# A change to a kernel

A Trainium2 kernel in raw Bass. Each change is traced through the code before it is run; then its result is given, and at the end why.

## The inputs

From the reference program:

~~~python
kernel_name = 'mk_adj_resnorm_d2_adj_r2_6ed1b0'
~~~

The reference program's inputs, by name, type and shape:

~~~text
x: float32 [8, 1024, 128]
adj: int32 [1024, 1024]
L0_gnn_W: float32 [128, 128]
L0_gnn_a: float32 [256, 1]
L1_gnn_wq: float32 [128, 128]
L1_gnn_bq: float32 [128]
L1_gnn_wk: float32 [128, 128]
L1_gnn_bk: float32 [128]
L1_gnn_wv: float32 [128, 128]
L1_gnn_bv: float32 [128]
L1_gnn_wo: float32 [128, 128]
L1_gnn_bo: float32 [128]
~~~

## The kernel

This version passes the check below. Parts that the changes do not touch are left out, as marked.

~~~python
import concourse.bass as bass
from concourse import mybir
from contextlib import ExitStack
F32 = mybir.dt.float32
BF16 = mybir.dt.bfloat16
F8 = mybir.dt.float8e4
F32R = mybir.dt.float32r
I32 = mybir.dt.int32
ACT = mybir.ActivationFunctionType
ALU = mybir.AluOpType
AX = mybir.AxisListType
B, N, F = 8, 1024, 128
H, D = 4, 32
P = 128
T = N // P
HALF = 512
NH = N // HALF
U = H * T
SQ = 32
EPS = 1e-5
SLOPE = 0.2
MASKED = -1e30
TURN = 12
B1_AT = TURN + U - 2 * T
S_BUF, P_BUF = 2, 3
GROUP = 4
G = U // GROUP
H_JOBS = [(0, 3), (3, 6), (6, 8)]
A_JOBS = 2 + len(H_JOBS) + NH + 1
LN_LINKS = 5
S12_LIMIT = 32.0
SUM_LIMIT = 2.0 ** -60
class Chain:
    def __init__(self, engine, sem, start):
        self.engine, self.sem, self.at = engine, sem, start
    def __call__(self, instruction):
        instruction.then_inc(self.sem, 1)
        self.at = self.at + 1
        self.engine.wait_ge(self.sem, self.at)
class Steps:
    def __init__(self, names):
        self.before, self.total = {}, 0
        for name in names.split():
            name, _, dmas = name.partition("*")
            self.before[name] = self.total
            self.total += 16 * int(dmas) if dmas else 1
PREP0 = Steps("x_in*1 xT xT_out h h_out s2 s2_out")
NORM = " stats aggr eps pow norm store*1"
TILE0 = Steps("in*2 xT xT_out s1 s1_out z lrelu bias e max neg exp pT pT_out agg rec y" + NORM)
PREP1 = Steps("x_in*1 xT xT_out k k_out v v_out")
HEAD = Steps("s e max some neg exp pT pT_out agg least rec rec_some o")
TILE1 = Steps("in*2 xT xT_out q q_out bias " + " ".join(f"head{h}_{n}" for h in range(H) for n in HEAD.before)
              + " oT oT_out proj y bo" + NORM)
BATCH_STEPS = PREP0.total + T * TILE0.total + PREP1.total + T * TILE1.total
def build(nc, x, adj, W, a, wq, bq, wk, bk, wv, bv, wo, bo, ident_in, out):
    ctx = ExitStack()
    with ctx:
        def sb(name, shape, dt):
            return ctx.enter_context(nc.sbuf_tensor(name, shape, dt))
        def sem(name):
            return ctx.enter_context(nc.semaphore(name))
# ... lines 62 to 88 left out
        y0 = sb("y0", [P, T, F], F32)
        rec0 = sb("rec0", [P, T], F32)
        x1 = sb("x1", [P, T, F], F32)
# ... lines 92 to 106 left out
        num = sb("num", [P, N], F32)
# ... lines 108 to 110 left out
        y1 = sb("y1", [P, T, F], F32)
        y1_flat = y1[:, :, :].rearrange("p t c -> p (t c)")
        stats = sb("stats", [P, 2, T, 6], F32)
        lnw = sb("lnw", [P, 2, 6, T], F32)
        pool_wait = sb("pool_wait", [P, T], F32)
        half_neg = sb("half_neg", [P, T], F32)
        s12_max = sb("s12_max", [P, T, 2], F32)
# ... lines 118 to 122 left out
        ps_s = [ctx.enter_context(nc.psum_tensor(f"ps_s{i}", [P, N], F32)) for i in range(2)]
        ps_o = [ctx.enter_context(nc.psum_tensor(f"ps_o{i}", [P, HALF], F32)) for i in range(2)]
        ps_ac = ctx.enter_context(nc.psum_tensor("ps_ac", [P, HALF], F32))
        ps_b = ctx.enter_context(nc.psum_tensor("ps_b", [P, HALF], F32))
# ... lines 127 to 143 left out
        x1_ready = sem("x1_ready")
# ... lines 145 to 155 left out
        o_den = sem("o_den")
        den_used = sem("den_used")
        o_evac = sem("o_evac")
        oT_ready = sem("oT_ready")
# ... lines 160 to 162 left out
        out_ready = sem("out_ready")
# ... lines 164 to 172 left out
        out_v = out.rearrange("b (p t) f -> b p t f", t=T)
# ... lines 174 to 179 left out
        def unit(b, k):
            return b * U + k + 1
        def y1_count(b, j=0):
            return 1 + 2 * b + j
        def tile0(b, t):
            return 1 + b * BATCH_STEPS + PREP0.total + t * TILE0.total
        def prep1(b):
            return tile0(b, T)
        def tile1(b, t):
            return prep1(b) + PREP1.total + t * TILE1.total
        @block.sync
        def _(sync):
# ... lines 192 to 202 left out
            for t in range(T):
                nc.sync.dma_start(adj_in[:, t, :], adj_v[:, t, :]).then_inc(adj_loaded[t], 16)
            def held(count):
                return count if isinstance(count, int) else sync.snap(count)
            def load_x(b):
                rows = x_v[held(b)]
                sync.wait_ge(x_lonely, held(T * b))
                nc.sync.dma_start(xnat[:, :, :], rows).then_inc(x_loaded, 16)
            def stack(b, h, wait_scores=True):
                rows = slice(h * D, (h + 1) * D)
                parts, used = held(2 * NH * (b + 1)), held(unit(b - 1, T * (h + 1) - 1))
                if h == 0:
                    sync.wait_ge(qk_lo, parts)
                if wait_scores:
                    sync.wait_ge(s_ready, used)
                for r in range(4):
                    at = slice(r * D, (r + 1) * D)
                    nc.sync.dma_start(q_st[at, h, :].bitcast(F32), qk[rows, r % 2, :].bitcast(F32)).then_inc(stacked[h], 16)
                    nc.sync.dma_start(k_st[at, h, :].bitcast(F32), qk[rows, 2 + r // 2, :].bitcast(F32)).then_inc(stacked[h], 16)
            def store(b):
                rows, ready = out_v[held(b)], held(b + 1)
                sync.wait_ge(out_ready, ready)
                nc.sync.dma_start(rows, y1[:, :, :]).then_inc(out_stored, 16)
            def body(b, more_x, more_b):
                if more_b:
                    for h in range(H):
                        stack(b + 1, h)
                if more_x:
                    load_x(b + 3)
                store(b)
            def general_path():
                adj_t = adj.rearrange("(p t) m -> p t m", t=T)
                with sync.Fori(0, B) as b:
                    xb, ob = x_v[b], out_v[b]
                    sync.wait_ge(turn, 1 + b * BATCH_STEPS)
                    nc.sync.dma_start(xnat[:, :, :], xb).then_inc(turn, 16)
                    with sync.Fori(0, T) as t:
# ... lines 240 to 242 left out
                        sync.wait_ge(turn, tile0(b, t) + TILE0.before["store"])
                        nc.sync.dma_start(out_v[b, :, t, :], g_y).then_inc(turn, 16)
                    sync.wait_ge(turn, prep1(b))
                    nc.sync.dma_start(xnat[:, :, :], ob).then_inc(turn, 16)
                    with sync.Fori(0, T) as t:
                        sync.wait_ge(turn, tile1(b, t))
                        nc.sync.dma_start(g_adj, adj_t[:, t, :]).then_inc(turn, 16)
                        nc.sync.dma_start(g_x, out_v[b, :, t, :]).then_inc(turn, 16)
                        sync.wait_ge(turn, tile1(b, t) + TILE1.before["store"])
                        nc.sync.dma_start(out_v[b, :, t, :], g_y).then_inc(turn, 16)
                sync.wait_ge(turn, 1 + B * BATCH_STEPS)
            load_x(1)
# ... lines 255 to 268 left out
        def _(pe):
            mm, tr = nc.tensor.matmul, nc.tensor.transpose
            def setup():
                pe.wait_ge(loaded, 16 * 11)
                for i in range(4):
                    tr(ps_b[:, i * P:(i + 1) * P], w_nat[:, i, :], ident[:, :])
                last = tr(ps_ac[:, 0:P], w_nat[:, 4, :], ident[:, :])
                last.then_inc(set_pe, 1)
                pe.wait_ge(set_act, 2)
                mm(ps_ac[:, 0:2], w_t[:, 0, :], a12[:, :], start=True, stop=True).then_inc(set_pe, 1)
            def setup_masks():
                pe.wait_ge(set_dve, 2 + T)
                for mt in range(T):
                    bank = ps_s[mt % 2][:, (mt // 2 % 2) * HALF:(mt // 2 % 2 + 1) * HALF].bitcast(BF16)
                    if mt >= 4:
                        pe.wait_ge(set_act, 2 + mt - 3)
                    for nt in range(T):
                        last = tr(bank[:, nt * P:(nt + 1) * P], adj01[:, nt, mt:N:T], ident16[:, :])
                    last.then_inc(set_pe, 1)
            def setup_degrees():
                pe.wait_ge(set_act, 2 + T)
                for c in range(NH):
                    for mt in range(T):
                        mm(ps_s[0][:, c * HALF:(c + 1) * HALF], ones16[:, :],
                           mask01[:, mt, c * HALF:(c + 1) * HALF], start=mt == 0, stop=mt == T - 1)
                for nt in range(T):
                    for mt in range(T):
                        last = mm(ps_s[1][:, nt:nt + 1], mask01[:, mt, nt * P:(nt + 1) * P],
                                  ones16[:, 0:1], start=mt == 0, stop=mt == T - 1)
                last.then_inc(set_pe, 1)
            def a_start(b, j, c_before):
                if j:
                    pe.wait_ge(a_evac, A_JOBS * b + j)
                elif c_before is not None:
                    pe.wait_ge(y1_evac, y1_count(c_before))
            def a_transpose(b, j, c_before):
                a_start(b, j, c_before)
                if j == 0:
                    pe.wait_ge(x_loaded, 16 * (b + 1))
                for i in range(4):
                    last = tr(ps_ac[:, i * P:(i + 1) * P], xnat[:, 4 * j + i, :], ident[:, :])
                last.then_inc(a_job, 1)
            def a_h(b, j):
                a_start(b, 2 + j, None)
                for i, t in enumerate(range(*H_JOBS[j])):
                    last = mm(ps_ac[:, i * (F + 2):(i + 1) * (F + 2)], xT[:, t * P:(t + 1) * P],
                              w_aug[:, :], start=True, stop=True)
                last.then_inc(a_job, 1)
            def a_s1(b, c):
                a_start(b, 2 + len(H_JOBS) + c, None)
                for i in range(4):
                    last = tr(ps_ac[:, i * P:(i + 1) * P], s12[:, 4 * c + i, 0:1].to_broadcast([P, P]), ident[:, :])
                last.then_inc(a_job, 1)
            def a_mean(b):
                a_start(b, A_JOBS - 1, None)
                pe.wait_ge(hsum_ready, b + 1)
                mm(ps_ac[:, 0:F], mean_of[:, :], hsum[:, :], start=True, stop=True).then_inc(a_job, 1)
            def b1_half(b, i, bank_free):
# ... lines 327 to 329 left out
                if i == 0:
                    pe.wait_ge(p0_ready, T * (b + 1))
                    if bank_free is not None:
                        pe.wait_ge(v_evac, bank_free)
                elif nt == lo and half == 0:
                    pe.wait_ge(y0_evac, len(H_JOBS) * b + j)
                for t in range(half * T // 2, (half + 1) * T // 2):
                    last = mm(ps_b[:, (nt - lo) * (F + 1):(nt - lo + 1) * (F + 1)], p0[:, t, nt * P:(nt + 1) * P],
                              haug[:, t, :], start=t == 0, stop=t == T - 1)
                if nt == hi - 1 and half == 1:
                    last.then_inc(y0_job, 1)
            def b_x1T(b, j, y0_free):
                if j == 0:
                    pe.wait_ge(x1_ready, b + 1)
                    pe.wait_ge(y0_evac, y0_free)
                else:
                    pe.wait_ge(x1T_evac, 2 * b + j)
                for i in range(4):
                    last = tr(ps_b[:, i * P:(i + 1) * P], x1[:, 4 * j + i, :], ident[:, :])
                last.then_inc(b_job, 1)
            def b_qk(b, j):
                if j == 0:
                    pe.wait_ge(x1T_evac, 2 * (b + 1))
                else:
                    pe.wait_ge(qk_lo, 4 * b + j)
                mm(ps_b[:, :], w_t[:, 1 + j // NH, :], x1T[:, (j % NH) * HALF:(j % NH + 1) * HALF],
                   start=True, stop=True).then_inc(b_job, 1)
            def b_v(b, j):
                if j == 0:
                    pe.wait_ge(qk_lo, 4 * (b + 1))
                else:
                    pe.wait_ge(v_evac, 2 * b + j)
                for i in range(4):
                    t = 4 * j + i
                    last = mm(ps_b[:, i * P:(i + 1) * P], x1T[:, t * P:(t + 1) * P], w_t[:, 3, :],
                              start=True, stop=True)
                last.then_inc(b_job, 1)
# ... lines 367 to 380 left out
            def values(b, k):
                h, pair, g = k // T, k % GROUP, k // GROUP
                if k % T == 0:
                    pe.wait_ge(v_ready, H * b + h + 1)
                if pair == 0 and not (isinstance(b, int) and b == 0 and g < 2):
                    pe.wait_ge(o_evac, G * b + g - 1)
                pe.wait_ge(p_ready, unit(b, k))
                for i in range(2):
                    for part in (p_hi, p_lo):
                        last = mm(ps_o[g % 2][:, :], vaug[:, h, 2 * pair + i, :],
                                  part[:, k % P_BUF, i * HALF:(i + 1) * HALF],
                                  start=pair == 0 and i == 0 and part is p_hi,
                                  stop=pair == GROUP - 1 and i == 1 and part is p_lo)
                last.then_inc(pv_done, 1)
            def c_project(b, j, a_before):
                if j == 0:
                    pe.wait_ge(oT_ready, b + 1)
                    pe.wait_ge(a_evac, a_before)
                else:
                    pe.wait_ge(y1_evac, y1_count(b, j))
                for i in range(4):
                    t = 4 * j + i
                    last = mm(ps_ac[:, i * P:(i + 1) * P], oT[:, t * P:(t + 1) * P], w_t[:, 4, :],
                              start=True, stop=True)
                last.then_inc(c_job, 1)
            def body(b, now, stage_a, stage_b, after):
                first = isinstance(b, int) and b < 0
                for s in range(TURN, TURN + U):
                    k = s + 2
                    if now and k < U:
                        scores(b, k)
                    elif after and k >= U:
                        scores(b + 1, k - U)
                    if stage_a:
                        if s in (12, 13):
                            a_transpose(b + 2, s - 12, None if first else b)
                        if s in (14, 15, 16):
                            a_h(b + 2, s - 14)
                        if s in (18, 19):
                            a_s1(b + 2, s - 18)
                        if s == 20:
                            a_mean(b + 2)
                        if s >= B1_AT:
                            b1_half(b + 2, s - B1_AT, 2 * (b + 2))
                    if stage_b:
                        if s in (17, 18):
                            b_x1T(b + 1, s - 17, len(H_JOBS) * (b + 2))
                        if 19 <= s < 23:
                            b_qk(b + 1, s - 19)
                        if s in (23, 24):
                            b_v(b + 1, s - 23)
                    if now and s in (36, 38):
                        c_project(b, (s - 36) // 2, A_JOBS * (b + 3) if stage_a else A_JOBS * B)
                    if now and s < U:
                        values(b, s)
                    elif after and s >= U:
                        values(b + 1, s - U)
            setup()
            pe.wait_ge(set_dve, 2)
            for j in range(2):
                a_transpose(0, j, None)
            for j in range(len(H_JOBS)):
                a_h(0, j)
            for c in range(NH):
                a_s1(0, c)
# ... lines 446 to 457 left out
            def g_x_prep(steps, base):
                pe.wait_ge(turn, base + steps.before["xT"])
                for t in range(T):
                    last = tr(ps_s[0][:, t * P:(t + 1) * P], xnat[:, t, :], ident[:, :])
                last.then_inc(turn, 1)
            def g_tile_start(steps, base):
                pe.wait_ge(turn, base + steps.before["xT"])
                tr(ps_b[:, 0:P], g_x, ident[:, :]).then_inc(turn, 1)
            def g_rows(base, steps, name, rhs, width):
                pe.wait_ge(turn, base + steps.before[name + "pT"])
                for m in range(T):
                    last = tr(ps_s[1][:, m * P:(m + 1) * P], g_p[:, m * P:(m + 1) * P], ident[:, :])
                last.then_inc(turn, 1)
                pe.wait_ge(turn, base + steps.before[name + "agg"])
                for m in range(T):
                    last = mm(ps_b[:, 0:width], g_pT[:, m * P:(m + 1) * P], rhs(m), start=m == 0, stop=m == T - 1)
                last.then_inc(turn, 1)
# ... lines 475 to 529 left out
        def _(act):
            def setup():
                act.wait_ge(set_pe, 1)
                nc.scalar.copy(w_t[:, 0:4, :], ps_b[:, :].rearrange("p (i o) -> p i o", o=P)).then_inc(set_act, 1)
                nc.scalar.copy(w_t[:, 4, :], ps_ac[:, 0:P]).then_inc(set_act, 1)
            def setup_masks():
                for mt in range(T):
                    bank = ps_s[mt % 2][:, (mt // 2 % 2) * HALF:(mt // 2 % 2 + 1) * HALF].bitcast(BF16)
                    act.wait_ge(set_pe, 2 + mt + 1)
                    nc.scalar.activation(mask01[:, mt, :], bank, ACT.Identity, saturate=False).then_inc(set_act, 1)
            def a_xT(b, j):
                act.wait_ge(a_job, A_JOBS * b + j + 1)
                nc.scalar.copy(xT[:, j * HALF:(j + 1) * HALF], ps_ac[:, :]).then_inc(a_evac, 1)
            def a_h(b, j):
                lo, hi = H_JOBS[j]
                act.wait_ge(a_job, A_JOBS * b + 2 + j + 1)
                if j == 0 and not (isinstance(b, int) and b == 0):
                    act.wait_ge(hsum_ready, b)
                    act.wait_ge(s12_chain, 2 * b)
                src = ps_ac[:, 0:(hi - lo) * (F + 2)].rearrange("p (t c) -> p t c", c=F + 2)
                nc.scalar.copy(haug[:, lo:hi, 0:F], src[:, :, 0:F])
                nc.scalar.copy(s12[:, lo:hi, :], src[:, :, F:F + 2]).then_inc(a_evac, 1)
            def a_exp(b):
                act.wait_ge(a_evac, A_JOBS * b + 2 + len(H_JOBS))
                if not (isinstance(b, int) and b == 0):
                    act.wait_ge(p0_raw, T * b)
                nc.scalar.activation(e_s2[:, :], s12[:, :, 1], ACT.Exp)
                nc.scalar.activation(e_s2s[:, :], s12[:, :, 1], ACT.Exp, scale=SLOPE).then_inc(e_ready, 1)
            def a_s1(b, c):
                act.wait_ge(a_job, A_JOBS * b + 2 + len(H_JOBS) + c + 1)
                nc.scalar.activation(e_s1[:, c * HALF:(c + 1) * HALF], ps_ac[:, :], ACT.Exp,
                                     scale=1.0 - SLOPE).then_inc(a_evac, 1)
            def a_mean(b):
                act.wait_ge(a_job, A_JOBS * (b + 1))
                nc.scalar.copy(hmean[:, :], ps_ac[:, 0:F]).then_inc(a_evac, 1)
            def b_x1T(b, j):
                act.wait_ge(b_job, 8 * b + j + 1)
                nc.scalar.copy(x1T[:, j * HALF:(j + 1) * HALF], ps_b[:, :]).then_inc(x1T_evac, 1)
            def b_qk(b, j):
                act.wait_ge(b_job, 8 * b + 2 + j + 1)
                if j == 0 and not (isinstance(b, int) and b == 0):
                    for h in range(H):
                        act.wait_ge(stacked[h], 16 * 8 * b)
                nc.scalar.activation(qk[:, 2 * (j // NH), (j % NH) * HALF:(j % NH + 1) * HALF], ps_b[:, :],
                                     ACT.Identity, bias=(bq_col, bk_col)[j // NH][:, :]).then_inc(qk_hi, 1)
            def b_v(b, h):
                act.wait_ge(v_evac, 2 * (b + 1))
                if not (isinstance(b, int) and b == 0):
                    act.wait_ge(pv_done, unit(b - 1, T * (h + 1) - 1))
                nc.scalar.copy(vaug[:, h, :, 0:D], v_nat[:, :, h * D:(h + 1) * D]).then_inc(v_hi, 1)
            def exp_unit(b, k):
                start = isinstance(b, int) and b == 0
                act.wait_ge(s_ready, unit(b, k))
                if not (start and k < 2):
                    act.wait_ge(p_ready, unit(b, k - 2))
                nc.scalar.activation(pr[:, k % 2, :], ps_s[k % S_BUF][:, :], ACT.Exp, scale=float(D) ** -0.5)
                if not (start and k < P_BUF):
                    act.wait_ge(pv_done, unit(b, k - (P_BUF if k >= U % P_BUF else U % P_BUF)))
                nc.scalar.activation(p_hi[:, k % P_BUF, :], ps_s[k % S_BUF][:, :], ACT.Exp,
                                     scale=float(D) ** -0.5).then_inc(p_hi_ready, 1)
            def group_out(b, g):
                h, c = g // NH, g % NH
                rows, cols = slice(h % 2 * 2 * D, (h % 2 + 1) * 2 * D), slice(c * HALF, (c + 1) * HALF)
                act.wait_ge(pv_done, unit(b, GROUP * (g + 1) - 1))
                if g % 4 == 0 and not (isinstance(b, int) and b == 0):
                    act.wait_ge(den_used, 2 * b - 1 + h // 2)
                nc.scalar.copy(low_den[rows, h // 2, cols], ps_o[g % 2][2 * D:4 * D, :]).then_inc(o_den, 1)
            def body(b, now, stage_a, stage_b, after):
                for s in range(TURN, TURN + U):
                    k = s + 1
                    if now and k < U:
                        exp_unit(b, k)
                    elif after and k >= U:
                        exp_unit(b + 1, k - U)
                    if s % GROUP == 0:
                        g = s // GROUP - 1
                        if now and g < G:
                            group_out(b, g)
                        elif after and g >= G:
                            group_out(b + 1, g - G)
                    if stage_a:
                        if s in (12, 13):
                            a_xT(b + 2, s - 12)
                        if s in (14, 15, 16):
                            a_h(b + 2, s - 14)
                        if s == 17:
                            a_exp(b + 2)
                        if s in (18, 19):
                            a_s1(b + 2, s - 18)
                        if s == 20:
                            a_mean(b + 2)
                    if stage_b:
                        if s in (17, 18):
                            b_x1T(b + 1, s - 17)
                        if 19 <= s < 23:
                            b_qk(b + 1, s - 19)
                        if s in (25, 26, 27):
                            b_v(b + 1, s - 25)
                        if s == 34:
                            b_v(b + 1, 3)
# ... lines 630 to 643 left out
            body(B - 1, True, False, False, False)
            def g_step(steps, base, name, dst, src, **bias):
                act.wait_ge(turn, base + steps.before[name])
                if bias:
                    nc.scalar.activation(dst, src, ACT.Identity, **bias).then_inc(turn, 1)
                else:
                    nc.scalar.copy(dst, src).then_inc(turn, 1)
            def g_exp(steps, base, name, scale):
                act.wait_ge(turn, base + steps.before[name + "exp"])
                nc.scalar.activation(g_p, g_e, ACT.Exp, bias=col[:, 1:2], scale=scale,
                                     accum_out=col[:, 2:3]).then_inc(turn, 1)
                g_step(steps, base, name + "pT_out", g_pT, ps_s[1][:, :])
# ... lines 656 to 681 left out
        def _(dve):
            v = nc.vector
            def setup():
                v.memset(ones16[:, :], 1.0)
                v.memset(mean_of[:, :], 1.0 / N)
                v.memset(half_neg[:, :], -0.5)
                v.memset(s12_max[:, :, :], 0.0)
                v.memset(den_min[:, :], 1.0).then_inc(y1_evac, 1)
                v.memset(poison[:, :], 0.0).then_inc(out_stored, 1)
                v.memset(haug[:, :, F:F + 1], 1.0)
                v.memset(vaug[:, :, :, :].bitcast(F32), 1.0)
                dve.wait_ge(loaded, 16 * 11)
                v.tensor_copy(w_aug[:, 0:F], w_nat[:, 0, :])
                v.tensor_scalar(masked_diag[:, :], ident[:, :], -MASKED, None, ALU.mult)
                v.tensor_copy(ident16[:, :], ident[:, :]).then_inc(set_dve, 1)
                dve.wait_ge(set_pe, 2)
                v.tensor_copy(w_aug[:, F:F + 2], ps_ac[:, 0:2]).then_inc(set_dve, 1)
            def setup_adj():
                for t in range(T):
                    dve.wait_ge(adj_loaded[t], 16)
                    v.tensor_scalar(adj01[:, t, :], adj_in[:, t, :], 0.0, None, ALU.not_equal).then_inc(set_dve, 1)
            def setup_masks():
                for mt in range(T):
                    dve.wait_ge(set_act, 2 + mt + 1)
                    last = v.tensor_scalar(mask_off[:, mt, :], mask01[:, mt, :], 1.0, None, ALU.subtract, saturate=False)
                last.then_inc(set_dve, 1)
            def setup_degrees():
                dve.wait_ge(set_pe, 2 + T + 1)
                v.tensor_scalar(lonely[:, :], ps_s[1][:, 0:T], 0.0, None, ALU.is_equal)
                v.tensor_scalar(oT[:, :], ps_s[0][:, :], 0.0, None, ALU.is_equal).then_inc(set_dve, 1)
                dve.wait_ge(set_dve, 2 + T + 2)
                v.transpose(y1_flat, oT[:, :]).then_inc(set_dve, 1)
                dve.wait_ge(set_dve, 2 + T + 3)
                v.tensor_copy(lonely_sq[:, :], y1_flat[:, 0:N:SQ])
            def a_hsum(b):
                dve.wait_ge(a_evac, A_JOBS * b + 2 + len(H_JOBS))
                v.tensor_reduce(hsum[:, :], haug[:, :, 0:F].rearrange("p t c -> p c t"), AX.X,
                                ALU.add).then_inc(hsum_ready, 1)
            def a_guard(b):
                link = Chain(dve, s12_chain, 2 * b)
                link(v.tensor_tensor(s12_max[:, :, :], s12_max[:, :, :], s12[:, :, :], ALU.max))
                link(v.scalar_tensor_tensor(out=s12_max[:, :, :], in0=s12[:, :, :], scalar=-1.0,
                                            in1=s12_max[:, :, :], op0=ALU.mult, op1=ALU.max))
            def a_weights(b, t):
                if t == 0:
                    dve.wait_ge(a_evac, A_JOBS * (b + 1))
                    dve.wait_ge(e_ready, b + 1)
                v.tensor_scalar(p0[:, t, :], e_s1[:, :], e_s2[:, t:t + 1], e_s2s[:, t:t + 1],
                                ALU.mult, ALU.max).then_inc(p0_raw, 1)
            def a_lonely(b, t):
                v.scalar_tensor_tensor(out=y0[:, t, :], in0=hmean[:, :], scalar=lonely[:, t:t + 1],
                                       in1=xnat[:, t, :], op0=ALU.mult, op1=ALU.add).then_inc(x_lonely, 1)
            def y0_rows(b, j):
                lo, hi = H_JOBS[j]
                sums = ps_b[:, 0:(hi - lo) * (F + 1)].rearrange("p (t c) -> p t c", c=F + 1)
                dve.wait_ge(y0_job, len(H_JOBS) * b + j + 1)
                link = Chain(dve, rec_chain, 2 * (len(H_JOBS) * b + j))
                link(v.tensor_tensor(rec0[:, lo:hi], sums[:, :, F], lonely[:, lo:hi], ALU.add))
                link(v.reciprocal(rec0[:, lo:hi], rec0[:, lo:hi]))
                dve.wait_ge(x_lonely, T * b + hi)
                for i, t in enumerate(range(lo, hi)):
                    last = v.scalar_tensor_tensor(out=y0[:, t, :], in0=sums[:, i, 0:F], scalar=rec0[:, t:t + 1],
                                                  in1=y0[:, t, :], op0=ALU.mult, op1=ALU.add)
                last.then_inc(y0_evac, 1)
                dve.wait_ge(y0_evac, len(H_JOBS) * b + j + 1)
                for t in range(lo, hi):
                    last = v.bn_stats(stats[:, 0, t, :], y0[:, t, :])
                last.then_inc(stats_ready[0], 1)
            def ln_variance(b, layer):
                link = Chain(dve, ln_chain[layer], LN_LINKS * b)
                dve.wait_ge(stats_ready[layer], (len(H_JOBS), 2)[layer] * (b + 1))
                even, odd = stats[:, layer, :, 0:3], stats[:, layer, :, 3:6]
                w = lnw[:, layer]
                v.tensor_tensor(w[:, 0, :], even[:, :, 1], odd[:, :, 1], ALU.add)
                v.tensor_tensor(w[:, 2, :], even[:, :, 2], odd[:, :, 2], ALU.add)
                link(v.tensor_tensor(w[:, 1, :], even[:, :, 1], odd[:, :, 1], ALU.subtract))
                link(v.scalar_tensor_tensor(out=w[:, 3, :], in0=w[:, 1, :], scalar=0.25, in1=w[:, 1, :],
                                            op0=ALU.mult, op1=ALU.mult))
                link(v.tensor_scalar(w[:, 3, :], w[:, 3, :], EPS, None, ALU.add))
                link(v.tensor_scalar(w[:, 0, :], w[:, 0, :], 0.5, None, ALU.mult))
                v.scalar_tensor_tensor(out=w[:, 4, :], in0=w[:, 2, :], scalar=1.0 / F, in1=w[:, 3, :],
                                       op0=ALU.mult, op1=ALU.add).then_inc(var_ready[layer], 1)
                dve.wait_ge(var_ready[layer], b + 1)
                link(v.scalar_tensor_tensor(out=poison[:, :], in0=w[:, 4, :], scalar=0.0, in1=poison[:, :],
                                            op0=ALU.mult, op1=ALU.add))
            def ln_apply(b, layer, src, dst):
                dve.wait_ge(rstd_ready[layer], b + 1)
                w = lnw[:, layer]
                for t in range(T):
                    last = v.tensor_scalar(dst[:, t, :], src[:, t, :], w[:, 0, t:t + 1], w[:, 5, t:t + 1],
                                           ALU.subtract, ALU.mult)
                return last
            def x1_rows(b):
                if not (isinstance(b, int) and b == 0):
                    dve.wait_ge(x1res_ready, b)
                ln_apply(b, 0, y0, x1).then_inc(x1_ready, 1)
            def qk_low(b, j):
                col = slice((j % NH) * HALF, (j % NH + 1) * HALF)
                dve.wait_ge(qk_hi, 4 * b + j + 1)
                if j == 0 and not (isinstance(b, int) and b == 0):
                    for h in range(H):
                        dve.wait_ge(stacked[h], 16 * 8 * b)
                v.scalar_tensor_tensor(out=qk[:, 2 * (j // NH) + 1, col], in0=ps_b[:, :],
                                       scalar=(bq_col, bk_col)[j // NH][:, :], in1=qk[:, 2 * (j // NH), col],
                                       op0=ALU.add, op1=ALU.subtract).then_inc(qk_lo, 1)
            def v_rows(b, j):
                dve.wait_ge(b_job, 8 * b + 6 + j + 1)
                if j == 0 and not (isinstance(b, int) and b == 0):
                    dve.wait_ge(v_ready, H * b)
                v.tensor_tensor(v_nat[:, 4 * j:4 * j + 4, :], ps_b[:, :].rearrange("p (t c) -> p t c", c=F),
                                bv_bc[:, :].unsqueeze(1).to_broadcast([P, 4, F]), ALU.add).then_inc(v_evac, 1)
            def low_part(b, k):
                dve.wait_ge(p_hi_ready, unit(b, k))
                v.tensor_tensor(p_lo[:, k % P_BUF, :], pr[:, k % 2, :], p_hi[:, k % P_BUF, :],
                                ALU.subtract).then_inc(p_ready, 1)
            def group_out(b, g):
                rows, cols = slice(g // NH * D, (g // NH + 1) * D), slice(g % NH * HALF, (g % NH + 1) * HALF)
                h = g // NH
                dve.wait_ge(o_den, G * b + g + 1)
                v.tensor_tensor(num[rows, cols], ps_o[g % 2][0:D, :], low_den[h % 2 * 2 * D:(h % 2 * 2 + 1) * D, h // 2, cols],
                                ALU.add).then_inc(o_evac, 1)
            def den_squares(b, i):
                link = Chain(dve, den_used, 2 * b + i)
                dve.wait_ge(o_den, G * b + G // 2 * (i + 1))
                v.memset(den_all[:, :], 0.0)
                link(v.transpose(oT[:, :], low_den[:, i, :]))
                for h in range(2 * i, 2 * i + 2):
                    rows = slice((h % 2 * 2 + 1) * D, (h % 2 * 2 + 2) * D)
                    last = v.tensor_tensor(den_sq[h * D:(h + 1) * D, :], oT[rows, 0:N:SQ], lonely_sq[rows, :], ALU.add)
                last.then_inc(den_sq_ready, 1)
            def den_reciprocals(b):
                link = Chain(dve, o_chain, 2 * b)
                dve.wait_ge(den_sq_ready, 2 * (b + 1))
                v.tensor_reduce(den_all[:, 0:1], den_sq[:, :], AX.X, ALU.min)
                v.tensor_reduce(den_all[:, 1:2], den_sq[:, :], AX.X, ALU.add)
                link(v.reciprocal(rec_sq[:, :], den_sq[:, :]))
                v.tensor_tensor(den_min[:, :], den_min[:, :], den_all[:, 0:1], ALU.min)
                v.scalar_tensor_tensor(out=poison[:, 0:1], in0=den_all[:, 1:2], scalar=0.0,
                                       in1=poison[:, 0:1], op0=ALU.mult, op1=ALU.add)
                link(v.transpose(oT[:, :], rec_sq[:, :].unsqueeze(2).to_broadcast([P, N // SQ, SQ])))
            def batch_out(b):
                dve.wait_ge(o_evac, G * (b + 1))
                v.tensor_tensor(oT[:, :], num[:, :], oT[:, :], ALU.mult).then_inc(oT_ready, 1)
            def y1_rows(b, j):
                dve.wait_ge(c_job, 2 * b + j + 1)
                if j == 0:
                    dve.wait_ge(x1res_ready, b + 1)
                    dve.wait_ge(out_stored, 1 + 16 * b)
                ts = slice(4 * j, 4 * j + 4)
                v.tensor_tensor(y1[:, ts, :], ps_ac[:, :].rearrange("p (t c) -> p t c", c=F), x1res[:, ts, :],
                                ALU.add).then_inc(y1_evac, 1)
                dve.wait_ge(y1_evac, y1_count(b, j + 1))
                for t in range(4 * j, 4 * j + 4):
                    last = v.bn_stats(stats[:, 1, t, :], y1[:, t, :])
                last.then_inc(stats_ready[1], 1)
            def body(b, now, stage_a, stage_b, after):
                for s in range(TURN, TURN + U):
                    if now and s < U:
                        low_part(b, s)
                    elif after and s >= U:
                        low_part(b + 1, s - U)
                    if s % GROUP == 1:
                        g = s // GROUP - 1
                        if now and g < G:
                            group_out(b, g)
                        elif after and g >= G:
                            group_out(b + 1, g - G)
                    if stage_b:
                        if s == 12:
                            ln_variance(b + 1, 0)
                        if s == 14:
                            x1_rows(b + 1)
                        if 19 <= s < 23:
                            qk_low(b + 1, s - 19)
                        if s in (23, 24):
                            v_rows(b + 1, s - 23)
                    if stage_a:
                        if s == 17:
                            a_hsum(b + 2)
                        if s == 18:
                            a_guard(b + 2)
                        if 20 <= s < 28:
                            a_weights(b + 2, s - 20)
                        if 22 <= s < 30:
                            a_lonely(b + 2, s - 22)
                        for j, (_, hi) in enumerate(H_JOBS):
                            if s == B1_AT + 2 * hi - 1:
                                y0_rows(b + 2, j)
                    if now:
                        if s == 25:
                            den_squares(b, 0)
                        if s == 33:
                            den_squares(b, 1)
                            den_reciprocals(b)
                        if s == 34:
                            batch_out(b)
                        if s == 36:
                            y1_rows(b, 0)
                        if s == 38:
                            y1_rows(b, 1)
                            ln_variance(b, 1)
                        if s == 40:
                            ln_apply(b, 1, y1, y1).then_inc(out_ready, 1)
            setup()
            setup_adj()
            a_hsum(0)
            a_guard(0)
            setup_masks()
            setup_degrees()
            for t in range(T):
                a_weights(0, t)
            for t in range(T):
                a_lonely(0, t)
            for j in range(len(H_JOBS)):
                y0_rows(0, j)
# ... lines 897 to 912 left out
            def in_tiles(row):
                return row.rearrange("p (q t) -> p t q", t=T)
            def by_tile(row):
                return row.rearrange("p (t q) -> p t q", t=T)
            def g_step(steps, base, name):
                dve.wait_ge(turn, base + steps.before[name])
            def g_norm(steps, base):
                g_step(steps, base, "stats")
                v.bn_stats(stats[:, 0, 0, :], g_y).then_inc(turn, 1)
                g_step(steps, base, "aggr")
                v.memset(col[:, 7:8], 0.0)
                v.bn_aggr(col[:, 5:7], stats[:, 0, 0, :]).then_inc(turn, 1)
                g_step(steps, base, "eps")
                v.tensor_scalar(col[:, 7:8], col[:, 6:7], EPS, None, ALU.add).then_inc(turn, 1)
                g_step(steps, base, "norm")
                v.tensor_scalar(g_y, g_y, col[:, 5:6], col[:, 7:8], ALU.subtract, ALU.mult).then_inc(turn, 1)
            def g_max(steps, base, name, scale):
                g_step(steps, base, name + "max")
                v.tensor_reduce(col[:, 0:1], g_e, AX.X, ALU.max).then_inc(turn, 1)
                if name:
                    g_step(steps, base, name + "some")
                    v.tensor_scalar(col[:, 3:4], col[:, 0:1], 0.5 * MASKED, None, ALU.is_gt).then_inc(turn, 1)
                g_step(steps, base, name + "neg")
                if name:
                    v.scalar_tensor_tensor(out=col[:, 1:2], in0=col[:, 0:1], scalar=-scale, in1=col[:, 3:4],
                                           op0=ALU.mult, op1=ALU.mult).then_inc(turn, 1)
                else:
                    v.tensor_scalar(col[:, 1:2], col[:, 0:1], -scale, None, ALU.mult).then_inc(turn, 1)
            def g_layer0_tile(b, t):
                base = tile0(b, t)
# ... lines 943 to 947 left out
                g_step(TILE0, base, "bias")
                v.tensor_scalar(by_tile(g_bias), in_tiles(g_adj), 1.0, 1e9, ALU.subtract, ALU.mult).then_inc(turn, 1)
                g_step(TILE0, base, "e")
                v.tensor_tensor(g_e, g_z, g_bias, ALU.add).then_inc(turn, 1)
# ... lines 952 to 955 left out
                v.scalar_tensor_tensor(out=g_y, in0=ps_b[:, 0:F], scalar=col[:, 2:3], in1=g_x,
                                       op0=ALU.mult, op1=ALU.add).then_inc(turn, 1)
                g_norm(TILE0, base)
            def g_layer1_tile(b, t):
                base = tile1(b, t)
                g_step(TILE1, base, "bias")
                v.tensor_scalar(by_tile(g_bias), in_tiles(g_adj), 0.0, MASKED, ALU.is_equal, ALU.mult).then_inc(turn, 1)
                for h in range(H):
                    name = f"head{h}_"
# ... lines 965 to 971 left out
                    g_step(TILE1, base, name + "rec_some")
                    v.tensor_tensor(col[:, 2:3], col[:, 2:3], col[:, 3:4], ALU.mult).then_inc(turn, 1)
                    g_step(TILE1, base, name + "o")
                    v.tensor_scalar(g_o[:, h * D:(h + 1) * D], ps_b[:, 0:D], col[:, 2:3], None,
                                    ALU.mult).then_inc(turn, 1)
                g_step(TILE1, base, "y")
                v.tensor_tensor(g_y, ps_b[:, 0:F], g_x, ALU.add).then_inc(turn, 1)
# ... lines 979 to 981 left out
            def general_path():
                dve.wait_ge(out_stored, 1 + 16 * B)
                v.tensor_scalar(g_wa2, ones16[:, :], w_aug[:, F + 1:F + 2], None, ALU.mult).then_inc(end_chain, 1)
                dve.wait_ge(end_chain, 5)
                with dve.Fori(0, B) as b:
                    with dve.Fori(0, T) as t:
                        g_layer0_tile(b, t)
                    g_step(PREP1, prep1(b), "v_out")
                    v.tensor_tensor(g_v[:, :, :], ps_s[0][:, :].rearrange("p (t c) -> p t c", c=F),
                                    bv_bc[:, :].unsqueeze(1).to_broadcast([P, T, F]), ALU.add).then_inc(turn, 1)
                    with dve.Fori(0, T) as t:
                        g_layer1_tile(b, t)
            dve.wait_ge(turn, 1)
            unsafe = dve.value_load(general[0:1, 0:1])
            with dve.If(unsafe != 0):
                general_path()
        @block.gpsimd
        def _(pool):
            def weights(b, t):
                pool.wait_ge(p0_raw, T * b + t + 1)
                nc.gpsimd.memset(pool_wait[:, t:t + 1], 0.0)
                nc.gpsimd.tensor_tensor(p0[:, t, :], p0[:, t, :], mask01[:, t, :],
                                        ALU.mult).then_inc(p0_ready, 1)
            def rstd(b, layer):
                pool.wait_ge(var_ready[layer], b + 1)
                nc.gpsimd.tensor_tensor(lnw[:, layer, 5, :], lnw[:, layer, 4, :], half_neg[:, :],
                                        ALU.pow).then_inc(rstd_ready[layer], 1)
            def residual(b):
                pool.wait_ge(x1_ready, b + 1)
                if not (isinstance(b, int) and b == 0):
                    pool.wait_ge(y1_evac, y1_count(b))
                nc.gpsimd.tensor_tensor(x1res[:, :, :], x1[:, :, :],
                                        bo_bc[:, :].unsqueeze(1).to_broadcast([P, T, F]),
                                        ALU.add).then_inc(x1res_ready, 1)
            def v_low(b, h):
                pool.wait_ge(v_hi, H * b + h + 1)
                nc.gpsimd.tensor_tensor(vaug[:, h, :, 2 * D:3 * D], v_nat[:, :, h * D:(h + 1) * D],
                                        vaug[:, h, :, 0:D].bitcast(F32), ALU.subtract).then_inc(v_ready, 1)
            def body(b, now, stage_a, stage_b):
                if stage_b:
                    rstd(b + 1, 0)
                if stage_a:
                    for t in range(T):
                        weights(b + 2, t)
                if stage_b:
                    for h in range(H):
                        v_low(b + 1, h)
                if now:
                    rstd(b, 1)
                if stage_b:
                    residual(b + 1)
            for t in range(T):
                weights(0, t)
            body(-1, False, True, True)
            with pool.Fori(0, B - 2) as b:
                body(b, True, True, True)
            body(B - 2, True, False, True)
            body(B - 1, True, False, False)
            def g_pow(steps, base):
                pool.wait_ge(turn, base + steps.before["pow"])
                nc.gpsimd.tensor_tensor(col[:, 7:8], col[:, 7:8], half_neg[:, 0:1], ALU.pow).then_inc(turn, 1)
            def general_path():
                with pool.Fori(0, B) as b:
                    with pool.Fori(0, T) as t:
                        g_pow(TILE0, tile0(b, t))
                    with pool.Fori(0, T) as t:
                        g_pow(TILE1, tile1(b, t))
            pool.wait_ge(turn, 1)
            unsafe = pool.value_load(general[0:1, 0:1])
            with pool.If(unsafe != 0):
                general_path()
_INS = ["x", "adj", "L0_gnn_W", "L0_gnn_a", "L1_gnn_wq", "L1_gnn_bq", "L1_gnn_wk", "L1_gnn_bk",
        "L1_gnn_wv", "L1_gnn_bv", "L1_gnn_wo", "L1_gnn_bo"]
def kernel(**inputs):
# ... lines 1056 to 1061 left out
    args = [nc.dram_tensor(n, v.shape, mybir.dt.from_np(v.dtype), kind="ExternalInput").ap()
            for n, v in arrays.items()]
    out = nc.dram_tensor("out_dram", (B, N, F), F32, kind="ExternalOutput").ap()
# ... lines 1065 to 1068 left out
~~~

## The check

Each version is built for the chip and then run in the instruction-level simulator with its race detector on. The run must end, and the outputs must be finite and agree with the reference within bounds. A version can fail by a data race, a semaphore race, a deadlock, NaN or inf, wrong values, a read of memory that it has not written, or a refusal by the build. The simulator fills memory that was never written with NaN and refuses most reads of bytes that still belong to an earlier tile.

## Change 1, to the kernel above

~~~diff
--- before.py
+++ after.py
@@ -21,6 +21,7 @@
 SLOPE = 0.2
 MASKED = -1e30
 TURN = 12
+C_AT = 37
 B1_AT = TURN + U - 2 * T
 S_BUF, P_BUF = 2, 3
 GROUP = 4
@@ -220,7 +221,7 @@
                     nc.sync.dma_start(q_st[at, h, :].bitcast(F32), qk[rows, r % 2, :].bitcast(F32)).then_inc(stacked[h], 16)
                     nc.sync.dma_start(k_st[at, h, :].bitcast(F32), qk[rows, 2 + r // 2, :].bitcast(F32)).then_inc(stacked[h], 16)
             def store(b):
-                rows, ready = out_v[held(b)], held(b + 1)
+                rows, ready = out_v[held(b)], held(2 * (b + 1))
                 sync.wait_ge(out_ready, ready)
                 nc.sync.dma_start(rows, y1[:, :, :]).then_inc(out_stored, 16)
             def body(b, more_x, more_b):
@@ -339,8 +340,8 @@
                 if nt == hi - 1 and half == 1:
                     last.then_inc(y0_job, 1)
             def b_x1T(b, j, y0_free):
+                pe.wait_ge(x1_ready, 2 * b + j + 1)
                 if j == 0:
-                    pe.wait_ge(x1_ready, b + 1)
                     pe.wait_ge(y0_evac, y0_free)
                 else:
                     pe.wait_ge(x1T_evac, 2 * b + j)
@@ -429,8 +430,8 @@
                             b_qk(b + 1, s - 19)
                         if s in (23, 24):
                             b_v(b + 1, s - 23)
-                    if now and s in (36, 38):
-                        c_project(b, (s - 36) // 2, A_JOBS * (b + 3) if stage_a else A_JOBS * B)
+                    if now and s in (C_AT, C_AT + 2):
+                        c_project(b, (s - C_AT) // 2, A_JOBS * (b + 3) if stage_a else A_JOBS * B)
                     if now and s < U:
                         values(b, s)
                     elif after and s >= U:
@@ -764,17 +765,17 @@
                 dve.wait_ge(var_ready[layer], b + 1)
                 link(v.scalar_tensor_tensor(out=poison[:, :], in0=w[:, 4, :], scalar=0.0, in1=poison[:, :],
                                             op0=ALU.mult, op1=ALU.add))
-            def ln_apply(b, layer, src, dst):
+            def ln_apply(b, layer, j, src, dst):
                 dve.wait_ge(rstd_ready[layer], b + 1)
                 w = lnw[:, layer]
-                for t in range(T):
+                for t in range(4 * j, 4 * j + 4):
                     last = v.tensor_scalar(dst[:, t, :], src[:, t, :], w[:, 0, t:t + 1], w[:, 5, t:t + 1],
                                            ALU.subtract, ALU.mult)
                 return last
-            def x1_rows(b):
-                if not (isinstance(b, int) and b == 0):
+            def x1_rows(b, j):
+                if j == 0 and not (isinstance(b, int) and b == 0):
                     dve.wait_ge(x1res_ready, b)
-                ln_apply(b, 0, y0, x1).then_inc(x1_ready, 1)
+                ln_apply(b, 0, j, y0, x1).then_inc(x1_ready, 1)
             def qk_low(b, j):
                 col = slice((j % NH) * HALF, (j % NH + 1) * HALF)
                 dve.wait_ge(qk_hi, 4 * b + j + 1)
@@ -849,8 +850,8 @@
                     if stage_b:
                         if s == 12:
                             ln_variance(b + 1, 0)
-                        if s == 14:
-                            x1_rows(b + 1)
+                        if s in (14, 15):
+                            x1_rows(b + 1, s - 14)
                         if 19 <= s < 23:
                             qk_low(b + 1, s - 19)
                         if s in (23, 24):
@@ -862,26 +863,27 @@
                             a_guard(b + 2)
                         if 20 <= s < 28:
                             a_weights(b + 2, s - 20)
-                        if 22 <= s < 30:
-                            a_lonely(b + 2, s - 22)
+                        if B1_AT <= s < B1_AT + T // 2:
+                            for t in range(2 * (s - B1_AT), 2 * (s - B1_AT) + 2):
+                                a_lonely(b + 2, t)
                         for j, (_, hi) in enumerate(H_JOBS):
                             if s == B1_AT + 2 * hi - 1:
                                 y0_rows(b + 2, j)
                     if now:
-                        if s == 25:
+                        if s == 30:
                             den_squares(b, 0)
                         if s == 33:
                             den_squares(b, 1)
+                        if s == 34:
                             den_reciprocals(b)
-                        if s == 34:
+                        if s == 35:
                             batch_out(b)
-                        if s == 36:
-                            y1_rows(b, 0)
-                        if s == 38:
-                            y1_rows(b, 1)
+                        if s in (C_AT, C_AT + 2):
+                            y1_rows(b, (s - C_AT) // 2)
+                        if s == C_AT + 3:
                             ln_variance(b, 1)
-                        if s == 40:
-                            ln_apply(b, 1, y1, y1).then_inc(out_ready, 1)
+                        if s in (C_AT + 5, C_AT + 6):
+                            ln_apply(b, 1, s - C_AT - 5, y1, y1).then_inc(out_ready, 1)
             setup()
             setup_adj()
             a_hsum(0)
@@ -999,7 +1001,7 @@
         def _(pool):
             def weights(b, t):
                 pool.wait_ge(p0_raw, T * b + t + 1)
-                nc.gpsimd.memset(pool_wait[:, t:t + 1], 0.0)
+                nc.gpsimd.tensor_tensor(pool_wait[:, t:t + 1], half_neg[:, 0:1], half_neg[:, 0:1], ALU.mult)
                 nc.gpsimd.tensor_tensor(p0[:, t, :], p0[:, t, :], mask01[:, t, :],
                                         ALU.mult).then_inc(p0_ready, 1)
             def rstd(b, layer):
@@ -1007,7 +1009,7 @@
                 nc.gpsimd.tensor_tensor(lnw[:, layer, 5, :], lnw[:, layer, 4, :], half_neg[:, :],
                                         ALU.pow).then_inc(rstd_ready[layer], 1)
             def residual(b):
-                pool.wait_ge(x1_ready, b + 1)
+                pool.wait_ge(x1_ready, 2 * (b + 1))
                 if not (isinstance(b, int) and b == 0):
                     pool.wait_ge(y1_evac, y1_count(b))
                 nc.gpsimd.tensor_tensor(x1res[:, :, :], x1[:, :, :],
~~~

### Trace

1. The hunks in order, with U = 32, T = 8, TURN = 12, so s runs 12 to 43 and B1_AT = 28.
- New `C_AT = 37`, a stage position.
- `store`: the wait on `out_ready` goes from b+1 to 2(b+1); buffer `y1`.
- `b_x1T`: the wait on `x1_ready` becomes 2b+j+1, for both j; reads `x1`, writes `ps_b`.
- PE body: `c_project` moves from s = 36, 38 to 37, 39; `oT`, `ps_ac`, `c_job`.
- `ln_apply` and `x1_rows` work on four tiles per call; `x1_ready` gets two increments per batch.
- DVE body: x1 at s = 14, 15; `a_lonely` at 28 to 31, two tiles each; `den_squares(b,0)` 25 to 30; `den_reciprocals` 33 to 34; `batch_out` 34 to 35; `y1_rows` at 37, 39; `ln_variance(b,1)` at 40; output norm at 42, 43.
- Pool `weights`: the memset of `pool_wait` becomes a multiply of `half_neg` by itself.
- `residual`: the wait on `x1_ready` becomes 2(b+1).

2. Does every stage still fall inside the loop? C_AT+6 = 43, and `range(TURN, TURN + U)` ends at 43. The pair loop gives s=28: t=0,1; 29: 2,3; 30: 4,5; 31: 6,7. All eight tiles are covered, each once.

3. `out_ready`: batch 0 brings it to 2, batch 3 to 8, batch 7 to 16. The store waits for 2, 8, 16. Could the DMA start with half of `y1` raw? The value 2(b+1) needs the second half of batch b, and `last` is the last of four in-order DVE instructions. The next overwrite of `y1` is behind `dve.wait_ge(out_stored, 1 + 16 * b)` in `y1_rows(b, 0)`, which for b=1 is 17: the initial 1 plus one completed store.

4. `x1_ready`: batch 0 gives 1 and 2, batch 4 gives 9 and 10, batch 7 gives 15 and 16. PE waits 1, 2; 9, 10; 15, 16, and reads `x1[:, 4 * j + i, :]`, exactly the half that is signalled. Pool waits 2, 10, 16 and reads everything. For overwriting, j=0 of batch b waits `x1res_ready` b, which is the residual of b-1 completed; j=1 follows on the same queue, so it inherits that wait. PE's reads of the old `x1` ended before `b_job` passed the transposes, which ACT waited on before `qk_hi`, which DVE waited on in `qk_low(b-1, 0)`. Both halves are covered.

5. Does the reordered wait in `b_x1T` block anything? x1 is issued by DVE at 14 and 15, PE asks at 17 and 18. DVE's x1 needs `rstd(b+1, 0)`, first in Pool's body, and `x1res_ready`. That residual is last in Pool's previous body, needing `rstd(b, 1)` from DVE s = 40, not anything of the new iteration. No cycle.

6. Is `a_lonely` at 28 to 31 too late or its data gone? It reads `hmean`, waited for through `dve.wait_ge(a_evac, A_JOBS * (b + 1))` at s = 20. The next write of `hmean` is the following batch's `a_mean`, behind PE's `hsum_ready` wait, and that `a_hsum` is issued at the next s = 17, after these reads on the in-order DVE. `xnat` is reloaded by `load_x(b+3)` only at `x_lonely` ≥ 8(b+3), the count after tile 7 of batch b+2. For loop b=0 that is 24.

7. `y0`: the norm of b+1 reads it at 14 and 15, `a_lonely(b+2)` rewrites it at 28 on the same queue. `y0_rows(b+2, 0)` comes at s = 33, the others at 39 and 43; each waits `x_lonely` 8b+hi. All increments are issued by 31, ahead of the first wait, so DVE does not wait on its own later work.

8. Sync holds `load_x(b+3)` before `store(b)`. Its wait is met at DVE s = 31, the store's at 43. The reload is needed by PE only at the next s = 12. No loop through the sync queue.

9. `den_squares(b,0)` at 30: is `low_den[:, 0]` still batch b's? ACT overwrites it at s = 36 in `group_out(b+1, 0)`, behind `act.wait_ge(den_used, 2 * b - 1 + h // 2)`, which is 2(b+1)-1 = 2b+1. The chain of `den_squares(b,0)` starts at 2b and gives 2b+1. DVE's own reads of groups 0 to 3 ended at s = 17. For the other half, `group_out(b+1, 4)` waits 2b+2, given at s = 33, after DVE's group 7 read earlier in that same s.

10. `oT`: the transposes at 30, 33 and 34 overwrite it. PE's reads for b-1 ended before `y1_rows(b-1, 1)` passed `c_job`. Between 34 and 35 DVE issues only `low_part` besides these, which touches `p_lo`. `batch_out` follows the link of the transpose, so its read has a completed writer. `num` is read at 35, and `group_out(b+1, 0)` writes its rows at 37. That gap is kept.

11. `den_all`, `den_min`, `poison`: `den_reciprocals` keeps its own instruction order and its `den_sq_ready` wait 2(b+1). `ln_variance(b, 1)` at 40 reads `poison` after the linked transpose that followed the last poison write. `o_chain` still starts at 2b.

12. Does the 37/39 placement deadlock? PE at 37: scores, b1_half 9, then `c_project(b, 0)`, which needs `oT_ready` from DVE 35, then `values(b+1, 5)`. DVE at 37: `low_part(b+1, 5)`, `group_out(b+1, 0)` (needs ACT 36, itself needing PE `values(b+1, 3)` at 35), then `y1_rows(b, 0)` needing c_project of 37. PE does not need that y1 until 39. DVE at 39: `y0_rows(b+2, 1)` needs b1_half 11 of PE 39, which precedes `c_project(b, 1)`, whose `y1_evac` wait 2b+2 was met at DVE 37. PE 40 then needs `y0_evac` from DVE 39. All arrows point back. Bodies of scores and b1_half are partly left out, but unchanged.

13. `ps_ac`: c_project waits `A_JOBS * (b + 3)`, all a-jobs through b+2, issued at s ≤ 20. The next `a_transpose` waits `y1_count` of its own b, which equals both evacuations of the preceding batch. No bank overlap.

14. Layer 1 norm: `ln_variance` at 40 raises `var_ready[1]`; Pool computes column 5; DVE waits `rstd_ready[1]` b+1 at 42 and 43. Is Pool stuck before it? Its weights need DVE 20 to 27, `v_low` needs ACT up to 34; neither depends on DVE 42. Pool rewrites column 5 of `lnw` only after the next `var_ready`, which DVE issues after both halves.

15. The Pool multiply: operands are fp32 SBUF of shape [P, 1], legal on Pool as for `g_pow`. Who writes `half_neg`? DVE's setup memset, issued before the first `p0_raw` increment that Pool waits for. Each Q7 core rereads only its own partitions; 0.25 is finite, and `pool_wait` has no printed reader.

16. Weighing: every renumbered semaphore has matching printed producers and consumers, and the moved stages keep their writers ahead of readers. The riskiest new access is the partial read of `x1` by PE after the first increment, closed by `pe.wait_ge(x1_ready, 2 * b + j + 1)`. The remaining doubt is an unprinted wait on the doubled semaphores. The forecast is a pass.

Verdict before the run: it passes the check (chance of passing: 91 in 100).

### Result

The version failed with a data race.

~~~text
RaceCondition: Single-core race (core 0)
WRITE(num) without proper synchronization with prior op READ(num) which is DVE instruction #244, but this WRITE is only synchronized with DVE instructions through #243.
Prior Instruction I-3859 : DVE TensorTensor wait:S[o_evac]>=R[DVE_tmp_3720] out=[dt.float32@oT_set:[[1024, 128], [1, 1024]]] in=[dt.float32@num_set:[[1024, 128], [1, 1024]], dt.float32@oT_set:[[1024, 128], [1, 1024]]] op=AluOpType.mult  update:S[oT_ready]++1
Current Instruction I-3871 : DVE TensorTensor wait:S[o_den]>=R[DVE_tmp_3868] out=[dt.float32@num_set:[[1024, 32], [1, 512]]] in=[dt.float32@ps_o0_set:[[512, 32], [1, 512]], dt.float32@work_set+2048:[[4096, 32], [1, 512]]] op=AluOpType.add  update:S[o_evac]++1
~~~

## Why change 1 failed

Another version passed the same check. Against the failing version:

~~~diff
--- before.py
+++ after.py
@@ -798,6 +798,8 @@
             def group_out(b, g):
                 rows, cols = slice(g // NH * D, (g // NH + 1) * D), slice(g % NH * HALF, (g % NH + 1) * HALF)
                 h = g // NH
+                if g == 0 and not (isinstance(b, int) and b == 0):
+                    dve.wait_ge(oT_ready, b)
                 dve.wait_ge(o_den, G * b + g + 1)
                 v.tensor_tensor(num[rows, cols], ps_o[g % 2][0:D, :], low_den[h % 2 * 2 * D:(h % 2 * 2 + 1) * D, h // 2, cols],
                                 ALU.add).then_inc(o_evac, 1)
~~~

The race is a write-after-read on `num` between two DVE instructions. `batch_out(b)` at s = 35 reads all of `num` and raises `oT_ready`. At s = 37, `37 % GROUP == 1` and g = 8, so `group_out(b + 1, 0)` writes rows 0 to 31, columns 0 to 511 of `num`. That matches I-3859 and I-3871. Its `o_den` wait traces through ACT s = 36 to PE `values(b + 1, 3)` at s = 35, before PE waits for `oT_ready` in `c_project(b, 0)` at s = 37. So nothing tells DVE that #244 finished.

In the passing kernel `y1_rows(b, 0)` stood at s = 36, one stage before that write. Its `c_job` wait followed `c_project`, which had waited `oT_ready`. The change puts `y1_rows` at s = 37, after `group_out` in the body.

The repair's `dve.wait_ge(oT_ready, b)`, called with b + 1, waits for `batch_out(b)`: a real cure of the missing order.

The deciding rule, that a DVE write needs a known end of an earlier DVE read of the same bytes, is the message's. The Trainium skill calls the VectorE queue strict FIFO and measures only read-after-write as stale, removed by one intervening op. Here two `low_part` calls intervene, so a chip is likely unharmed (not run).

On a chip. Only the checker objects to this; by the code and the pages no harm to the result on a chip follows (not run).

The trace in hindsight. Step 10 went wrong: "`num` is read at 35, and `group_out(b+1, 0)` writes its rows at 37. That gap is kept." Stage distance was taken as order, and the distance was not even kept: the read moved from 34 to 35. No wait was named for the pair. Step 12 had listed the decisive order itself, "`group_out(b+1, 0)` (needs ACT 36, itself needing PE `values(b+1, 3)` at 35), then `y1_rows(b, 0)`", but used it only to look for deadlock. Asking which DVE wait before that write depends on `oT_ready` would have shown that `y1_rows` supplied one, through `c_job`, and that it now comes after the write. Step 16's claim that moved stages keep writers ahead of readers left out this write after a read. Step 5 has a slip of index that does not change its conclusion: the residual that `x1_rows(b + 1, 0)` waits for is `residual(b)` in Pool's body of b - 1, where it follows `rstd(b - 1, 1)`, not `rstd(b, 1)`. The counts in the other steps hold on recount.

To carry over. To be applied to DVE code as here: when a stage holding a cross-engine wait moves within the engine's body, list the same-engine overwrites it used to precede and name the wait or explicit drain that now proves each earlier read complete; between two DVE instructions, queue order and stage distance do not satisfy this race detector.
